# First full version of the two-layer hybrid block (attention and LoRA mixture, run twice) as one hand-scheduled raw kernel: a static work plan, five engine programs, and counted semaphores

A Trainium2 kernel in raw Bass, reviewed for correctness before it was run.

## The reference

~~~python
import numpy as np
import jax
import jax.numpy as jnp
def _softmax(x, axis=-1):
    return jax.nn.softmax(x, axis=axis)
def _gelu(x):
    return jax.nn.gelu(x, approximate=True)
def _silu(x):
    return jax.nn.silu(x)
def _sigmoid(x):
    return jax.nn.sigmoid(x)
def _layernorm(x, axis=-1, eps=1e-05):
    m = jnp.mean(x, axis=axis, keepdims=True)
    v = jnp.var(x, axis=axis, keepdims=True)
    return (x - m) / jnp.sqrt(v + eps)
def _scatter_add(tgt, idx, src, axis=0):
    return tgt.at[idx].add(src)
def _segment_sum(src, seg, n):
    return jax.ops.segment_sum(src, seg, n)
kernel_name = 'mk_hybrid_d1_jaxref_r8_bd0821'
def setup_inputs(seed: int=0):
    np.random.seed(seed)
    _w = jnp.asarray
    def _L0_attn_a_setup():
        import jax, jax.numpy as jnp
        import numpy as np
        N_HEADS = 32
        N_KV_HEADS = 8
        DIM = 512
        HEAD_DIM = DIM // N_HEADS
        N_REP = N_HEADS // N_KV_HEADS
        ROPE_THETA = 10000.0
        def _apply_rope(x):
            seq = x.shape[2]
            hd = x.shape[-1]
            inv_freq = 1.0 / ROPE_THETA ** (jnp.arange(0, hd, 2, dtype=jnp.float32) / hd)
            angles = jnp.arange(seq, dtype=jnp.float32)[:, None] * inv_freq[None, :]
            cos = jnp.cos(angles)[None, None]
            sin = jnp.sin(angles)[None, None]
            x1 = x[..., 0::2]
            x2 = x[..., 1::2]
            r1 = x1 * cos - x2 * sin
            r2 = x1 * sin + x2 * cos
            return jnp.stack([r1, r2], axis=-1).reshape(x.shape)
        key = jax.random.key(seed)
        k1, k2, k3 = jax.random.split(key, 3)
        bs, seq = (1, 256)
        x = jax.random.normal(k1, (bs, seq, DIM), dtype=jnp.float32)
        w_qkv = jax.random.normal(k2, (DIM, HEAD_DIM * (N_HEADS + 2 * N_KV_HEADS)), dtype=jnp.float32) * 0.02
        w_o = jax.random.normal(k3, (N_HEADS * HEAD_DIM, DIM), dtype=jnp.float32) * 0.02
        return {'x': x, 'w_qkv': w_qkv, 'w_o': w_o}
    _L0_attn_a_in = _L0_attn_a_setup()
    def _L0_attn_b_setup():
        import jax, jax.numpy as jnp
        import numpy as np
        DIM = 512
        N_HEADS = 32
        N_KV_HEADS = 8
        HEAD_DIM = DIM // N_HEADS
        N_REP = N_HEADS // N_KV_HEADS
        THETA = 10000.0
        B, S = (4, 128)
        def _rope_cos_sin(seq_len):
            freqs = 1.0 / THETA ** (jnp.arange(0, HEAD_DIM, 2, dtype=jnp.float32) / HEAD_DIM)
            t = jnp.arange(seq_len, dtype=jnp.float32)
            ang = jnp.outer(t, freqs)
            return (jnp.cos(ang), jnp.sin(ang))
        def _apply_rope(x, cos, sin):
            xr = x[..., 0::2]
            xi = x[..., 1::2]
            c = cos[None, :, None, :]
            s = sin[None, :, None, :]
            out_r = xr * c - xi * s
            out_i = xr * s + xi * c
            return jnp.stack([out_r, out_i], axis=-1).reshape(x.shape)
        key = jax.random.key(seed)
        ks = jax.random.split(key, 5)
        sc = 1.0 / np.sqrt(DIM).astype(np.float32)
        x = jax.random.normal(ks[0], (B, S, DIM), jnp.float32)
        wq = jax.random.normal(ks[1], (DIM, N_HEADS * HEAD_DIM), jnp.float32) * sc
        wk = jax.random.normal(ks[2], (DIM, N_KV_HEADS * HEAD_DIM), jnp.float32) * sc
        wv = jax.random.normal(ks[3], (DIM, N_KV_HEADS * HEAD_DIM), jnp.float32) * sc
        wo = jax.random.normal(ks[4], (N_HEADS * HEAD_DIM, DIM), jnp.float32) * sc
        return {'x': x, 'wq': wq, 'wk': wk, 'wv': wv, 'wo': wo}
    _L0_attn_b_in = _L0_attn_b_setup()
    def _L0_ffn_setup():
        import jax, jax.numpy as jnp
        import numpy as np
        B, S, D_IN, D_OUT = (2, 256, 512, 512)
        E, K, R = (8, 2, 16)
        SCALING = 32.0 / 16.0
        key = jax.random.key(seed)
        ks = jax.random.split(key, 6)
        x = jax.random.normal(ks[0], (B, S, D_IN), dtype=jnp.float32)
        gate_w = jax.random.normal(ks[1], (E, D_IN), dtype=jnp.float32) * 0.02
        base_w = jax.random.normal(ks[2], (D_OUT, D_IN), dtype=jnp.float32) * 0.02
        base_b = jax.random.normal(ks[3], (D_OUT,), dtype=jnp.float32) * 0.02
        lora_A = jax.random.normal(ks[4], (E, R, D_IN), dtype=jnp.float32) * 0.02
        lora_B = jax.random.normal(ks[5], (E, D_OUT, R), dtype=jnp.float32) * 0.02
        return {'x': x, 'gate_w': gate_w, 'base_w': base_w, 'base_b': base_b, 'lora_A': lora_A, 'lora_B': lora_B}
    _L0_ffn_in = _L0_ffn_setup()
    _d = {'L0_attn_a_x': _L0_attn_a_in['x'], 'L0_attn_a_w_qkv': _L0_attn_a_in['w_qkv'], 'L0_attn_a_w_o': _L0_attn_a_in['w_o'], 'L0_attn_b_wq': _L0_attn_b_in['wq'], 'L0_attn_b_wk': _L0_attn_b_in['wk'], 'L0_attn_b_wv': _L0_attn_b_in['wv'], 'L0_attn_b_wo': _L0_attn_b_in['wo'], 'L0_ffn_gate_w': _L0_ffn_in['gate_w'], 'L0_ffn_base_w': _L0_ffn_in['base_w'], 'L0_ffn_base_b': _L0_ffn_in['base_b'], 'L0_ffn_lora_A': _L0_ffn_in['lora_A'], 'L0_ffn_lora_B': _L0_ffn_in['lora_B']}
    _x0 = _d['L0_attn_a_x']
    _d['L0_attn_a_x'] = jax.random.normal(jax.random.fold_in(jax.random.key(seed), 1), (8, 256, 512), dtype=_x0.dtype)
    del _x0
    return _d
def reference(L0_attn_a_x, L0_attn_a_w_qkv, L0_attn_a_w_o, L0_attn_b_wq, L0_attn_b_wk, L0_attn_b_wv, L0_attn_b_wo, L0_ffn_gate_w, L0_ffn_base_w, L0_ffn_base_b, L0_ffn_lora_A, L0_ffn_lora_B):
    def _L0_attn_a_ref(x, w_qkv, w_o):
        import jax, jax.numpy as jnp
        import numpy as np
        N_HEADS = 32
        N_KV_HEADS = 8
        DIM = 512
        HEAD_DIM = DIM // N_HEADS
        N_REP = N_HEADS // N_KV_HEADS
        ROPE_THETA = 10000.0
        def _apply_rope(x):
            seq = x.shape[2]
            hd = x.shape[-1]
            inv_freq = 1.0 / ROPE_THETA ** (jnp.arange(0, hd, 2, dtype=jnp.float32) / hd)
            angles = jnp.arange(seq, dtype=jnp.float32)[:, None] * inv_freq[None, :]
            cos = jnp.cos(angles)[None, None]
            sin = jnp.sin(angles)[None, None]
            x1 = x[..., 0::2]
            x2 = x[..., 1::2]
            r1 = x1 * cos - x2 * sin
            r2 = x1 * sin + x2 * cos
            return jnp.stack([r1, r2], axis=-1).reshape(x.shape)
        bs, seq, _ = x.shape
        qkv = x @ w_qkv
        q_sz = N_HEADS * HEAD_DIM
        kv_sz = N_KV_HEADS * HEAD_DIM
        xq = qkv[..., :q_sz].reshape(bs, seq, N_HEADS, HEAD_DIM).transpose(0, 2, 1, 3)
        xk = qkv[..., q_sz:q_sz + kv_sz].reshape(bs, seq, N_KV_HEADS, HEAD_DIM).transpose(0, 2, 1, 3)
        xv = qkv[..., q_sz + kv_sz:].reshape(bs, seq, N_KV_HEADS, HEAD_DIM).transpose(0, 2, 1, 3)
        xq = _apply_rope(xq)
        xk = _apply_rope(xk)
        keys = jnp.repeat(xk, N_REP, axis=1)
        values = jnp.repeat(xv, N_REP, axis=1)
        scale = 1.0 / jnp.sqrt(jnp.float32(HEAD_DIM))
        scores = jnp.einsum('bhsd,bhtd->bhst', xq, keys) * scale
        causal = jnp.tril(jnp.ones((seq, seq), dtype=bool))[None, None]
        scores = jnp.where(causal, scores, -jnp.inf)
        probs = jax.nn.softmax(scores, axis=-1)
        out = jnp.einsum('bhst,bhtd->bhsd', probs, values)
        out = out.transpose(0, 2, 1, 3).reshape(bs, seq, N_HEADS * HEAD_DIM)
        return out @ w_o
    def _L0_attn_b_ref(x, wq, wk, wv, wo):
        import jax, jax.numpy as jnp
        import numpy as np
        DIM = 512
        N_HEADS = 32
        N_KV_HEADS = 8
        HEAD_DIM = DIM // N_HEADS
        N_REP = N_HEADS // N_KV_HEADS
        THETA = 10000.0
        B, S = (4, 128)
        def _rope_cos_sin(seq_len):
            freqs = 1.0 / THETA ** (jnp.arange(0, HEAD_DIM, 2, dtype=jnp.float32) / HEAD_DIM)
            t = jnp.arange(seq_len, dtype=jnp.float32)
            ang = jnp.outer(t, freqs)
            return (jnp.cos(ang), jnp.sin(ang))
        def _apply_rope(x, cos, sin):
            xr = x[..., 0::2]
            xi = x[..., 1::2]
            c = cos[None, :, None, :]
            s = sin[None, :, None, :]
            out_r = xr * c - xi * s
            out_i = xr * s + xi * c
            return jnp.stack([out_r, out_i], axis=-1).reshape(x.shape)
        bsz, seq_len, _ = x.shape
        q = (x @ wq).reshape(bsz, seq_len, N_HEADS, HEAD_DIM)
        k = (x @ wk).reshape(bsz, seq_len, N_KV_HEADS, HEAD_DIM)
        v = (x @ wv).reshape(bsz, seq_len, N_KV_HEADS, HEAD_DIM)
        cos, sin = _rope_cos_sin(seq_len)
        q = _apply_rope(q, cos, sin)
        k = _apply_rope(k, cos, sin)
        k = jnp.repeat(k, N_REP, axis=2)
        v = jnp.repeat(v, N_REP, axis=2)
        scores = jnp.einsum('bqhd,bkhd->bhqk', q, k) / np.float32(np.sqrt(HEAD_DIM))
        mask = jnp.triu(jnp.full((seq_len, seq_len), -jnp.inf, dtype=scores.dtype), k=1)
        scores = scores + mask
        attn = jax.nn.softmax(scores.astype(jnp.float32), axis=-1).astype(q.dtype)
        out = jnp.einsum('bhqk,bkhd->bqhd', attn, v).reshape(bsz, seq_len, N_HEADS * HEAD_DIM)
        return out @ wo
    def _L0_ffn_ref(x, gate_w, base_w, base_b, lora_A, lora_B):
        import jax, jax.numpy as jnp
        import numpy as np
        B, S, D_IN, D_OUT = (2, 256, 512, 512)
        E, K, R = (8, 2, 16)
        SCALING = 32.0 / 16.0
        gate_logits = jnp.einsum('bsd,ed->bse', x, gate_w)
        weights, selected = jax.lax.top_k(gate_logits, K)
        weights = jax.nn.softmax(weights.astype(jnp.float32), axis=2).astype(x.dtype)
        result = jnp.einsum('bsd,od->bso', x, base_w) + base_b
        w_full = jnp.sum(jax.nn.one_hot(selected, E, dtype=x.dtype) * weights[..., None], axis=2)
        low = jnp.einsum('bsd,erd->ebsr', x, lora_A)
        lora_out = jnp.einsum('ebsr,eor,bse->bso', low, lora_B, w_full)
        result = result + SCALING * lora_out
        return result
    x = L0_attn_a_x
    x = x + _L0_attn_a_ref(_layernorm(x, axis=-1), L0_attn_a_w_qkv, L0_attn_a_w_o)
    x = x + _L0_ffn_ref(_layernorm(x, axis=-1), L0_ffn_gate_w, L0_ffn_base_w, L0_ffn_base_b, L0_ffn_lora_A, L0_ffn_lora_B)
    x = x + _L0_attn_b_ref(_layernorm(x, axis=-1), L0_attn_b_wq, L0_attn_b_wk, L0_attn_b_wv, L0_attn_b_wo)
    x = x + _L0_ffn_ref(_layernorm(x, axis=-1), L0_ffn_gate_w, L0_ffn_base_w, L0_ffn_base_b, L0_ffn_lora_A, L0_ffn_lora_B)
    return x
_drawn_inputs = setup_inputs
def setup_inputs(seed=0):
    import zlib
    import numpy as np
    out = dict(_drawn_inputs(seed))
    spreads = {}
    factors = {}
    for name, (base, spread) in spreads.items():
        noise = np.random.default_rng([zlib.crc32(name.encode()), seed]).standard_normal(out[name].shape)
        drawn = base * np.exp(spread * noise) if base else spread * noise
        out[name] = jnp.asarray(drawn.astype(out[name].dtype))
    for name, factor in factors.items():
        out[name] = (out[name] * factor).astype(out[name].dtype)
    return out
~~~

## The kernel

A first version; none has passed the check yet.

The kernel runs layernorm, grouped-query attention, layernorm and a top-2 LoRA mixture, with two sets of attention weights, over eight batches of 256 tokens that stay in SBUF in `X`. `plan()` lays out one software-pipelined order of work items, and each engine but sync walks that list and emits only its own part, so projections of the next batch and the FFN of the previous one fill the gaps of attention. Products with the weights use float32r high and low parts in three passes, and the scores fold the three terms into one contraction of 48 rows. The PSUM banks `T` and `G` rotate through tables built from the plan, and each semaphore raised through `done` counts up by one per call.

~~~python
from contextlib import ExitStack
import concourse.bass as bass
from concourse import mybir
F32 = mybir.dt.float32
F32R = mybir.dt.float32r
BF16 = mybir.dt.bfloat16
U32 = mybir.dt.uint32
ALU = mybir.AluOpType
ACT = mybir.ActivationFunctionType
AX = mybir.AxisListType
P = 128
D = 512
NT = 16
NB = 8
NL = 2
SLOTS = NL * NB
EPS = 1e-5
SCALING = 2.0
def plan():
    prog = []
    def add(*item):
        prog.append(item)
    def pre(s, *names):
        if s < SLOTS:
            for n in names:
                if n in ("aT0", "aT1", "aM0", "aM1"):
                    add(n[:2], 2 * s + int(n[2]))
                elif n == "aL":
                    add("aL", s)
                elif n in ("aS0", "aS1"):
                    for i in range(5):
                        add("aS", 2 * s + int(n[2]), i)
    def post(s, *names):
        if s >= 0:
            for n in names:
                if n in ("fL", "fG", "fW"):
                    add(n, s)
                else:
                    add(n[:2], 2 * s + int(n[2]))
    wk = iter(range(26))
    def weights(n):
        for _ in range(n):
            add("W", next(wk))
    weights(4)
    pre(0, "aL", "aT0", "aM0", "aT1", "aM1", "aS0", "aS1")
    pre(1, "aL", "aT0")
    for s in range(SLOTS + 1):
        for g in range(8):
            u = 8 * s + g
            live = s < SLOTS
            if live:
                add("S", u)
            if g % 2 == 0 and u >= 2:
                if live or g == 0:
                    add("PV", u // 2 - 1)
            if g % 2 == 1 and u >= 3 and (live or g == 1):
                add("OT", (u - 1) // 2 - 1)
            if g == 0:
                pre(s + 1, "aM0", "aT1")
            if g == 1:
                pre(s + 1, "aM1")
            if g == 2:
                post(s - 1, "oT0", "oT1")
                pre(s + 1, "aS0")
            if g == 3:
                post(s - 1, "oM0", "oM1")
            if g == 4:
                post(s - 1, "fL")
                pre(s + 1, "aS1")
            if g == 5:
                post(s - 1, "fT0", "fT1", "fA0")
            if g == 6:
                post(s - 1, "fA1", "fG", "fB0")
                pre(s + 2, "aL")
            if s == 0:
                weights(2 if g < 7 else 0)
            if s in (6, 8) and g in (4, 5, 6, 7):
                weights(1)
            if live:
                add("PT", u, 0)
                add("PT", u, 1)
            if g == 7:
                post(s - 1, "fB1", "fW")
                pre(s + 2, "aT0")
                post(s - 1, "fC0", "fC1")
            if live:
                add("PT", u, 2)
    return prog
def hybrid_block_kernel(nc, x_in, wqa, woa, wqb, wob, wg, wb, wl, bias_in, trig_in, iden_in, idb_in,
                        mask_in, iota_in, out):
    prog = plan()
    tuse, guse, xuse = {}, {}, {}
    tfree, gfree, xfree = [], [], []
    for item in prog:
        k = item[0]
        if k in ("aT", "oT", "fT"):
            tuse[item] = len(tfree)
            tfree.append((k[0] + "l", item[1]))
            xuse[(k[0], item[1])] = len(xfree)
            xfree.append(({"a": "aK", "o": "oM", "f": "fB"}[k[0]], item[1]))
        elif k == "aS":
            tuse[item] = len(tfree)
            n, i = item[1:]
            tfree.append(("kt", n) if i == 0 else (("qa", 2 * n + (i - 2) // 2) if i % 2 == 0 else
                                                  ("qd", 2 * n + (i - 1) // 2)))
        elif k == "PT":
            tuse[item] = len(tfree)
            tfree.append(("p" + "abc"[item[2]], item[1]))
        elif k == "OT":
            tuse[item] = len(tfree)
            tfree.append(("on", item[1]))
        elif k == "fW":
            tuse[item] = len(tfree)
            tfree.append(("wl", item[1]))
        elif k == "aM":
            guse[("aQ", item[1])] = len(gfree)
            gfree.append(("uq", item[1]))
            guse[("aK", item[1])] = len(gfree)
            gfree.append(("av", item[1]))
        elif k == "oM":
            guse[("oM", item[1])] = len(gfree)
            gfree.append(("ox", item[1]))
        elif k == "fA":
            guse[("fA", item[1])] = len(gfree)
            gfree.append(("fg", item[1]))
        elif k == "fB":
            guse[("fB", item[1])] = len(gfree)
            gfree.append(("fx", item[1]))
    with ExitStack() as ctx:
        def sb(name, shape, dt):
            return ctx.enter_context(nc.sbuf_tensor(name, shape, dt))
        def pb(name, shape):
            return ctx.enter_context(nc.psum_tensor(name, shape, F32))
        X = sb("X", [P, NT, D], F32)
        Wst = sb("Wst", [P, 2, 768], F32)
        WQh = sb("WQh", [P, 4, 768], F32R)
        WQl = sb("WQl", [P, 4, 768], F32R)
        WOh = sb("WOh", [P, 4, D], F32R)
        WOl = sb("WOl", [P, 4, D], F32R)
        WGh = sb("WGh", [P, 4, 136], F32R)
        WGl = sb("WGl", [P, 4, 136], F32R)
        WBh = sb("WBh", [P, 4, D], F32R)
        WBl = sb("WBl", [P, 4, D], F32R)
        WLh = sb("WLh", [P, D], F32R)
        WLl = sb("WLl", [P, D], F32R)
        xn = sb("xn", [P, 2, D], F32)
        at = sb("at", [P, 2, D], F32)
        XH = sb("XH", [P, 2, D], F32R)
        XL = sb("XL", [P, 2, D], F32R)
        U1 = sb("U1", [P, 2, 40, 8], F32)
        U2 = sb("U2", [P, 2, 40, 8], F32)
        Sst = sb("Sst", [P, 40, 64], F32R)
        QT = sb("QT", [P, 2, 4, 4, 2, 128], F32R)
        KT = sb("KT", [P, 2, 4, 256], F32R)
        V = sb("V", [P, 2, 2, 8, 32], F32)
        P0 = sb("P0", [P, 4, 128], F32)
        P1 = sb("P1", [P, 4, 256], F32)
        PTs = sb("PTs", [P, 2, 3, 512], F32)
        Os = sb("Os", [P, 512], F32)
        rc = sb("rc", [P, 16], F32)
        nm = sb("nm", [P, 2, 8], F32)
        st6 = sb("st6", [P, 2, 2, 6], F32)
        mv = sb("mv", [P, 2, 2, 2], F32)
        ve = sb("ve", [P, 2, 2], F32)
        rs = sb("rs", [P, 2, 2], F32)
        mh = sb("mh", [P, 2], F32)
        glo = sb("glo", [P, 2, 136], F32)
        mx = sb("mx", [P, 2, 8], F32)
        mi = sb("mi", [P, 2, 8], U32)
        gd = sb("gd", [P, 2], F32)
        gx = sb("gx", [P, 2], F32)
        gn = sb("gn", [P, 2], F32)
        wsel = sb("wsel", [P, 2, 2], F32)
        mif = sb("mif", [P, 2, 2], F32)
        t1 = sb("t1", [P, 2, 8], F32)
        t2 = sb("t2", [P, 2, 8], F32)
        wf = sb("wf", [P, 2, 8], F32)
        lw = sb("lw", [P, 2, 128], F32)
        LH = sb("LH", [P, 256], F32R)
        LL = sb("LL", [P, 256], F32R)
        bias = sb("bias", [P, D], F32)
        trig = sb("trig", [P, 2, 4, 8], F32)
        iden = sb("iden", [P, 128], F32)
        idb = sb("idb", [P, 128], BF16)
        mask = sb("mask", [P, 512], BF16)
        iota = sb("iota", [P, 8], F32)
        S0 = pb("S0", [P, 4, 128])
        S1 = pb("S1", [P, 4, 256])
        T = [pb(f"T{i}", [P, 512]) for i in range(2)]
        O = pb("O", [P, 512])
        G = [pb(f"G{i}", [P, 512]) for i in range(2)]
        sems, made, known = {}, {}, {}
        def sem(name):
            if name not in sems:
                sems[name] = ctx.enter_context(nc.semaphore("s_" + name))
            return sems[name]
        def done(ins, name, n):
            assert made.get(name, 0) == n, (name, n, made.get(name))
            made[name] = n + 1
            ins.then_inc(sem(name), 1)
        def need(e, name, n, step=1):
            v = step * (n + 1)
            if n >= 0 and known.get((id(e), name), 0) < v:
                known[(id(e), name)] = v
                e.wait_ge(sem(name), v)
        def tbank(e, item):
            k = tuse[item]
            if k >= 2:
                need(e, *tfree[k - 2])
            return T[k % 2]
        def tb(item):
            return T[tuse[item] % 2]
        def gbank(e, key):
            k = guse[key]
            if k >= 2:
                need(e, *gfree[k - 2])
            return G[k % 2]
        def gb(key):
            return G[guse[key] % 2]
        def cols(dram, c, n):
            return dram[c * P:(c + 1) * P, 0:n]
        wch = []
        for c in range(4):
            wch.append((cols(wqa, c, 768), WQh[:, c, :], WQl[:, c, :], 768))
        for c in range(4):
            wch.append((cols(woa, c, D), WOh[:, c, :], WOl[:, c, :], D))
        for c in range(4):
            wch.append((cols(wg, c, 136), WGh[:, c, :], WGl[:, c, :], 136))
        for c in range(4):
            wch.append((cols(wb, c, D), WBh[:, c, :], WBl[:, c, :], D))
        wch.append((cols(wl, 0, D), WLh[:, :], WLl[:, :], D))
        for c in range(4):
            wch.append((cols(wqb, c, 768), WQh[:, c, :], WQl[:, c, :], 768))
        for c in range(4):
            wch.append((cols(wob, c, D), WOh[:, c, :], WOl[:, c, :], D))
        wland = [PTs[:, k // 2, :, :].rearrange("p a b -> p (a b)")[:, (k % 2) * 768:(k % 2 + 1) * 768]
                 if k < 4 else Wst[:, k % 2, 0:wch[k][3]] for k in range(len(wch))]
        names = [it[1] for it in prog if it[0] == "W"]
        nw = len(wch)
        assert names[:nw] == list(range(nw))
        def wlanded(e, k):
            if k < 4:
                need(e, f"wf{k}", 0, 16)
            else:
                need(e, f"wd{k % 2}", (k - 4) // 2, 16)
        block = ctx.enter_context(nc.Block())
        @block.sync
        def _(e):
            def load(dst, src, name):
                e.dma_start(dst, src).then_inc(sem(name), 16)
            def xload(b):
                load(X[:, 2 * b:2 * b + 2, :],
                     x_in[256 * b:256 * b + 256, :].rearrange("(t p) d -> p t d", p=P), f"x{b}")
            xload(0)
            load(iden[:, :], iden_in, "c_id")
            load(wland[0], wch[0][0], "wf0")
            load(wland[1], wch[1][0], "wf1")
            load(trig[:, :, :, :].rearrange("p a b c -> p (a b c)"), trig_in, "c_trig")
            load(wland[2], wch[2][0], "wf2")
            load(wland[3], wch[3][0], "wf3")
            load(mask[:, :], mask_in, "c_mask")
            load(idb[:, :], idb_in, "c_idb")
            for b in range(1, NB):
                xload(b)
            load(bias[:, :], bias_in, "c_bias")
            load(iota[:, :], iota_in, "c_iota")
            for k in range(4, nw):
                if k >= 6:
                    need(e, "wlo", k - 2)
                load(wland[k], wch[k][0], f"wd{k % 2}")
            for n in range(NT):
                need(e, "fx", NT + n)
                e.dma_start(out[n * P:(n + 1) * P, :], X[:, n, :]).then_inc(sem("out"), 16)
            e.wait_ge(sem("out"), 16 * NT)
        @block.tensor
        def _(e):
            def front(c, n):
                item = (c + "T", n)
                if c == "o":
                    need(e, "on", 4 * (n // 2) + 3)
                    src = at[:, n % 2, :]
                else:
                    need(e, c + "xn", n)
                    src = xn[:, n % 2, :]
                need(e, "c_id", 0, 16)
                t = tbank(e, item)
                for k in range(4):
                    ins = e.transpose(t[:, k * P:(k + 1) * P], src[:, k * P:(k + 1) * P], iden[:, :])
                done(ins, c + "t", n)
            def proj(c, n, bank, wh, wlo, first=True, last=True):
                k = xuse[(c, n)] % 2
                need(e, c + "h", n)
                need(e, c + "l", n)
                for j in range(4):
                    xh = XH[:, k, j * P:(j + 1) * P]
                    xl = XL[:, k, j * P:(j + 1) * P]
                    e.matmul(bank, xh, wh(j), start=(first and j == 0), stop=False, skip_group_check=True)
                    e.matmul(bank, xh, wlo(j), start=False, stop=False, skip_group_check=True)
                    ins = e.matmul(bank, xl, wh(j), start=False, stop=(last and j == 3),
                                   skip_group_check=True)
                return ins
            def v_aM(n):
                need(e, "wlo", 3 if n < 16 else 20)
                g = gbank(e, ("aQ", n))
                done(proj("a", n, g[:, :], lambda j: WQh[:, j, 0:512], lambda j: WQl[:, j, 0:512]), "aQ", n)
                g = gbank(e, ("aK", n))
                done(proj("a", n, g[:, 0:256], lambda j: WQh[:, j, 512:768], lambda j: WQl[:, j, 512:768]),
                     "aK", n)
            def v_aS(n, i):
                t = tbank(e, ("aS", n, i))
                need(e, "sl", n)
                for j in range(4):
                    h = 32 + 2 * j if i == 0 else (i - 1) * 8 + 2 * j
                    src = Sst[:, h:h + 2, :].rearrange("p a b -> p (a b)").bitcast(F32)
                    ins = e.transpose(t[:, j * P:(j + 1) * P], src, iden[:, :])
                done(ins, "st", 5 * n + i)
            def v_S(u):
                s, g = divmod(u, 8)
                gg, r0 = g // 2, 64 * (g % 2)
                b = s % 2
                need(e, "c_mask", 0, 16)
                need(e, "c_idb", 0, 16)
                for n in (2 * s, 2 * s + 1):
                    need(e, "kt", n)
                    if gg % 2 == 0:
                        need(e, "qd", 2 * n + gg // 2)
                    else:
                        need(e, "qa", 2 * n + gg // 2)
                need(e, "e0", u - 1)
                e.matmul(S0[:, :, :].rearrange("p a b -> p (a b)"), idb[:, :], mask[:, :],
                         start=True, stop=False, skip_group_check=True)
                for j in range(4):
                    ins = e.matmul(S0[:, j, :], QT[r0:r0 + 48, b, gg, j, 0, :], KT[r0:r0 + 48, b, gg, 0:128],
                                   start=False, stop=True, skip_group_check=True)
                done(ins, "s0", u)
                need(e, "e1", u - 1)
                for h in range(2):
                    e.matmul(S1[:, 2 * h:2 * h + 2, 128:256], idb[:, :],
                             mask[:, 0:256].rearrange("p (a b) -> p a b", a=2),
                             start=True, stop=False, skip_group_check=True)
                for j in range(4):
                    ins = e.matmul(S1[:, j, :], QT[r0:r0 + 48, b, gg, j, 1, :], KT[r0:r0 + 48, b, gg, :],
                                   start=False, stop=True, skip_group_check=True)
                done(ins, "s1", u)
            def v_PT(u, i):
                need(e, "e0" if i == 0 else "e1", u)
                t = tbank(e, ("PT", u, i))
                for j in range(4):
                    src = P0[:, j, :] if i == 0 else P1[:, j, (i - 1) * P:i * P]
                    ins = e.transpose(t[:, j * P:(j + 1) * P], src, iden[:, :])
                done(ins, "pt", 3 * u + i)
            def v_PV(p):
                s = p // 4
                for u in (2 * p, 2 * p + 1):
                    for i in "abc":
                        need(e, "p" + i, u)
                need(e, "av", 2 * s + 1)
                need(e, "vinit", 0)
                need(e, "oc", p - 1)
                for u in (2 * p, 2 * p + 1):
                    g, q = u % 8, 64 * (u % 2)
                    e.matmul(O[q:q + 32, :], V[:, s % 2, 0, g, :], PTs[:, u % 2, 0, :],
                             start=True, stop=True, skip_group_check=True)
                    e.matmul(O[q + 32:q + 64, :], V[:, s % 2, 0, g, :], PTs[:, u % 2, 1, :],
                             start=True, stop=False, skip_group_check=True)
                for u in (2 * p, 2 * p + 1):
                    g, q = u % 8, 64 * (u % 2)
                    ins = e.matmul(O[q + 32:q + 64, :], V[:, s % 2, 1, g, :], PTs[:, u % 2, 2, :],
                                   start=False, stop=True, skip_group_check=True)
                done(ins, "pv", p)
            def v_OT(p):
                need(e, "oc", p)
                t = tbank(e, ("OT", p))
                for j in range(4):
                    ins = e.transpose(t[:, j * P:(j + 1) * P], Os[:, j * P:(j + 1) * P], iden[:, :])
                done(ins, "oT", p)
            def v_oM(n):
                need(e, "wlo", 7 if n < 16 else 24)
                g = gbank(e, ("oM", n))
                done(proj("o", n, g[:, :], lambda j: WOh[:, j, :], lambda j: WOl[:, j, :]), "oM", n)
            def v_fA(n):
                need(e, "wlo", 11)
                g = gbank(e, ("fA", n))
                done(proj("f", n, g[:, 0:136], lambda j: WGh[:, j, :], lambda j: WGl[:, j, :]), "fA", n)
            def v_fB(n):
                need(e, "wlo", 15)
                g = gbank(e, ("fB", n))
                done(proj("f", n, g[:, :], lambda j: WBh[:, j, :], lambda j: WBl[:, j, :], last=False),
                     "fB", n)
            def v_fW(s):
                t = tbank(e, ("fW", s))
                for i in range(2):
                    need(e, "lw", 2 * s + i)
                    ins = e.transpose(t[:, i * P:(i + 1) * P], lw[:, i, :], iden[:, :])
                done(ins, "wt", s)
            def v_fC(n):
                need(e, "wlo", 16)
                need(e, "wh", n // 2)
                need(e, "wl", n // 2)
                g = gb(("fB", n))
                i = n % 2
                e.matmul(g[:, :], LH[:, i * P:(i + 1) * P], WLh[:, :], start=False, stop=False,
                         skip_group_check=True)
                e.matmul(g[:, :], LH[:, i * P:(i + 1) * P], WLl[:, :], start=False, stop=False,
                         skip_group_check=True)
                done(e.matmul(g[:, :], LL[:, i * P:(i + 1) * P], WLh[:, :], start=False, stop=True,
                              skip_group_check=True), "fC", n)
            for item in prog:
                k, a = item[0], item[1:]
                if k in ("aT", "oT", "fT"):
                    front(k[0], *a)
                elif k == "aM":
                    v_aM(*a)
                elif k == "aS":
                    v_aS(*a)
                elif k == "S":
                    v_S(*a)
                elif k == "PT":
                    v_PT(*a)
                elif k == "PV":
                    v_PV(*a)
                elif k == "OT":
                    v_OT(*a)
                elif k == "oM":
                    v_oM(*a)
                elif k == "fA":
                    v_fA(*a)
                elif k == "fB":
                    v_fB(*a)
                elif k == "fW":
                    v_fW(*a)
                elif k == "fC":
                    v_fC(*a)
        @block.scalar
        def _(e):
            def copy(dst, src):
                return e.activation(dst, src, ACT.Copy)
            def front_h(c, n):
                k = xuse[(c, n)]
                need(e, c + "t", n)
                if k >= 2:
                    need(e, *xfree[k - 2])
                done(copy(XH[:, k % 2, :], tb((c + "T", n))[:, :]), c + "h", n)
            def s_W(k):
                if k >= nw:
                    return
                wlanded(e, k)
                if 17 <= k < 21:
                    need(e, "aK", 15)
                if 21 <= k:
                    need(e, "oM", 15)
                n = wch[k][3]
                done(copy(wch[k][1], wland[k]), "whi", k)
            def s_aM(n):
                need(e, "uk", n)
                s = n // 2
                if s >= 2:
                    need(e, "pv", 4 * (s - 2) + 3)
                need(e, "vinit", 0)
                done(copy(V[:, s % 2, n % 2, :, 0:16],
                          gb(("aK", n))[:, 128:256].rearrange("p (g d) -> p g d", d=16)), "av", n)
                need(e, "ro", n)
                need(e, "st", 5 * (n - 1) + 4)
                need(e, "sinit", 0)
                for r in range(2):
                    done(copy(Sst[:, 0:32, 32 * r:32 * r + 16].rearrange("p a (h f) -> p h a f", h=2),
                              U1[:, :, 0:32, :]), f"hq{r}", n)
                for r in range(2):
                    done(copy(Sst[:, 32:40, 16 * r:16 * r + 16].rearrange("p a (h f) -> p h a f", h=2),
                              U1[:, :, 32:40, :]), f"hk{r}", n)
            def s_aS(n, i):
                if i in (0, 2, 4):
                    t = tb(("aS", n, i))
                    s, q = divmod(n, 2)
                    need(e, "st", 5 * n + i)
                    if i == 0:
                        if s >= 2:
                            need(e, "s1", 8 * (s - 2) + 7)
                        done(copy(KT[:, s % 2, :, q * P:(q + 1) * P],
                                  t[:, :].rearrange("p (g k) -> p g k", g=4)), "kt", n)
                    else:
                        if s >= 2:
                            need(e, "s1", 8 * (s - 2) + 7)
                        done(copy(QT[:, s % 2, i - 1, :, q, :],
                                  t[:, :].rearrange("p (g k) -> p g k", g=4)), "qa", 2 * n + (i - 2) // 2)
            def s_S(u):
                need(e, "m0", u)
                need(e, "pt", 3 * (u - 1) + 0)
                for j in range(4):
                    ins = e.activation(P0[:, j, :], S0[:, j, :], ACT.Exp, bias=nm[:, u % 2, j:j + 1])
                done(ins, "e0", u)
                need(e, "m1", u)
                need(e, "pt", 3 * (u - 1) + 2)
                for j in range(4):
                    ins = e.activation(P1[:, j, :], S1[:, j, :], ACT.Exp, bias=nm[:, u % 2, 4 + j:5 + j])
                done(ins, "e1", u)
            def s_PT(u, i):
                if i == 1:
                    return
                need(e, "pt", 3 * u + i)
                if u >= 2:
                    need(e, "pv", (u - 2) // 2)
                else:
                    need(e, "wlo", 3)
                done(copy(PTs[:, u % 2, i, :], tb(("PT", u, i))[:, :]), "p" + "abc"[i], u)
            def s_PV(p):
                need(e, "pv", p)
                need(e, "oT", p - 1)
                done(copy(Os[:, :], O[:, :]), "oc", p)
            def s_fA(n):
                need(e, "fA", n)
                need(e, "lw", n - 2)
                done(copy(glo[:, n % 2, :], gb(("fA", n))[:, 0:136]), "fg", n)
            def s_fG(s):
                need(e, "gd", s)
                done(e.activation(gx[:, :], gd[:, :], ACT.Exp), "gx", s)
            def s_fW(s):
                need(e, "wt", s)
                need(e, "fC", 2 * s - 1)
                done(copy(LH[:, :], tb(("fW", s))[:, 0:256]), "wh", s)
            for item in prog:
                k, a = item[0], item[1:]
                if k == "W":
                    s_W(*a)
                elif k in ("aT", "oT", "fT"):
                    front_h(k[0], *a)
                elif k == "aM":
                    s_aM(*a)
                elif k == "aS":
                    s_aS(*a)
                elif k == "S":
                    s_S(*a)
                elif k == "PT":
                    s_PT(*a)
                elif k == "PV":
                    s_PV(*a)
                elif k == "fA":
                    s_fA(*a)
                elif k == "fG":
                    s_fG(*a)
                elif k == "fW":
                    s_fW(*a)
        @block.vector
        def _(e):
            def front_l(c, n):
                k = xuse[(c, n)]
                need(e, c + "h", n)
                if k >= 2:
                    need(e, *xfree[k - 2])
                done(e.tensor_tensor(XL[:, k % 2, :], tb((c + "T", n))[:, :], XH[:, k % 2, :].bitcast(F32),
                                     ALU.subtract), c + "l", n)
            def v_W(k):
                if k >= nw:
                    return
                need(e, "whi", k)
                if 17 <= k < 21:
                    need(e, "aK", 15)
                if 21 <= k:
                    need(e, "oM", 15)
                done(e.tensor_tensor(wch[k][2], wland[k], wch[k][1].bitcast(F32), ALU.subtract), "wlo", k)
            def ln(c, s):
                w = 0 if c == "a" else 1
                if c == "a":
                    if s < NB:
                        need(e, f"x{s}", 0, 16)
                    else:
                        need(e, "fx", 2 * (s - NB) + 1)
                else:
                    need(e, "ox", 2 * s + 1)
                for i in range(2):
                    t = (2 * s + i) % NT
                    done(e.bn_stats(st6[:, w, i, :], X[:, t, :]), "nb" + c, 2 * s + i)
                for i in range(2):
                    need(e, "nb" + c, 2 * s + i)
                    done(e.bn_aggr(mv[:, w, i, :], st6[:, w, i, :]), "ng" + c, 2 * s + i)
                need(e, "ng" + c, 2 * s + 1)
                need(e, "np" + c, s - 1)
                done(e.tensor_scalar(ve[:, w, :], mv[:, w, :, 1], EPS, None, ALU.add), "ne" + c, s)
                need(e, "np" + c, s)
                for i in range(2):
                    n = 2 * s + i
                    t = n % NT
                    need(e, lnfree[(c, s)][0], lnfree[(c, s)][1] + i)
                    done(e.tensor_scalar(xn[:, i, :], X[:, t, :], mv[:, w, i, 0:1], rs[:, w, i:i + 1],
                                         ALU.subtract, ALU.mult), c + "xn", n)
            lnfree, last = {}, None
            for it in prog:
                if it[0] in ("aL", "fL"):
                    lnfree[(it[0][0], it[1])] = (last[0] + "t", 2 * last[1]) if last else ("at", -2)
                    last = (it[0][0], it[1])
            def v_aM(n):
                q = n % 2
                need(e, "c_trig", 0, 16)
                need(e, "aQ", n)
                need(e, "hk1", n - 1)
                need(e, "lk", n - 1)
                g = gb(("aQ", n))[:, :].rearrange("p (h a f) -> p h a f", h=2, f=8)
                def tr(i, h):
                    return trig[:, q, i, :].unsqueeze(1).unsqueeze(1).to_broadcast([P, 2, h, 8])
                e.tensor_tensor(U1[:, :, 0:32, :], g, tr(0, 32), ALU.mult)
                done(e.tensor_tensor(U2[:, :, 0:32, :], g, tr(1, 32), ALU.mult), "uq", n)
                need(e, "aK", n)
                g = gb(("aK", n))[:, 0:128].rearrange("p (h a f) -> p h a f", h=2, f=8)
                e.tensor_tensor(U1[:, :, 32:40, :], g, tr(2, 8), ALU.mult)
                done(e.tensor_tensor(U2[:, :, 32:40, :], g, tr(3, 8), ALU.mult), "uk", n)
                need(e, "uk", n)
                e.tensor_tensor(U1[:, 0, :, :], U1[:, 0, :, :], U2[:, 1, :, :], ALU.subtract)
                done(e.tensor_tensor(U1[:, 1, :, :], U1[:, 1, :, :], U2[:, 0, :, :], ALU.add), "ro", n)
                need(e, "ro", n)
                need(e, "hq0", n)
                done(e.tensor_tensor(Sst[:, 0:32, 16:32].rearrange("p a (h f) -> p h a f", h=2),
                                     U1[:, :, 0:32, :],
                                     Sst[:, 0:32, 0:16].rearrange("p a (h f) -> p h a f", h=2).bitcast(F32),
                                     ALU.subtract), "lq", n)
                need(e, "hk0", n)
                need(e, "hk1", n)
                done(e.tensor_tensor(Sst[:, 32:40, 32:48].rearrange("p a (h f) -> p h a f", h=2),
                                     U1[:, :, 32:40, :],
                                     Sst[:, 32:40, 0:16].rearrange("p a (h f) -> p h a f", h=2).bitcast(F32),
                                     ALU.subtract), "lk", n)
                need(e, "lq", n)
                need(e, "lk", n)
            def v_aS(n, i):
                if i in (1, 3):
                    t = tb(("aS", n, i))
                    s, q = divmod(n, 2)
                    need(e, "st", 5 * n + i)
                    if s >= 2:
                        need(e, "s1", 8 * (s - 2) + 7)
                    done(e.tensor_copy(QT[:, s % 2, i - 1, :, q, :],
                                       t[:, :].rearrange("p (g k) -> p g k", g=4)), "qd", 2 * n + (i - 1) // 2)
            def v_S(u):
                need(e, "s0", u)
                need(e, "e1", u - 2)
                done(e.tensor_reduce(nm[:, u % 2, 0:4], S0[:, :, :], AX.X, ALU.max, negate=True), "m0", u)
                need(e, "s1", u)
                done(e.tensor_reduce(nm[:, u % 2, 4:8], S1[:, :, :], AX.X, ALU.max, negate=True), "m1", u)
            def v_PT(u, i):
                if i != 1:
                    return
                need(e, "pt", 3 * u + i)
                if u >= 2:
                    need(e, "pv", (u - 2) // 2)
                else:
                    need(e, "wlo", 3)
                done(e.tensor_copy(PTs[:, u % 2, i, :], tb(("PT", u, i))[:, :]), "pb", u)
            def v_OT(p):
                s, gg = divmod(p, 4)
                need(e, "oT", p)
                need(e, "ot", 2 * s - 1)
                t = tb(("OT", p))[:, :].rearrange("p (j a q d) -> p j a q d", j=4, a=2, q=2)
                need(e, "on", p - 1)
                done(e.reciprocal(rc[:, :].rearrange("p (j a q) -> p j a q", j=4, a=2), t[:, :, :, :, 16]),
                     "rc", p)
                need(e, "rc", p)
                for q in range(2):
                    dst = at[:, q, gg * 128:(gg + 1) * 128].rearrange("p (a j d) -> p j a d", a=2, j=4)
                    rb = rc[:, :].rearrange("p (j a q) -> p j a q", j=4, a=2)[:, :, :, q]
                    ins = e.tensor_tensor(dst, t[:, :, :, q, 0:16],
                                          rb.unsqueeze(3).to_broadcast([P, 4, 2, 16]), ALU.mult)
                done(ins, "on", p)
            def v_oM(n):
                t = n % NT
                need(e, "oM", n)
                done(e.tensor_tensor(X[:, t, :], gb(("oM", n))[:, :], X[:, t, :], ALU.add), "ox", n)
            def v_fG(s):
                need(e, "c_iota", 0, 16)
                for i in range(2):
                    n = 2 * s + i
                    need(e, "fg", n)
                    lg = glo[:, i, 128:136]
                    done(e.max(mx[:, i, :], lg), "mx", n)
                for i in range(2):
                    n = 2 * s + i
                    need(e, "mx", n)
                    done(e.max_index(mi[:, i, :], mx[:, i, :], glo[:, i, 128:136]), "mi", n)
                need(e, "gx", s - 1)
                done(e.tensor_tensor(gd[:, :], mx[:, :, 1], mx[:, :, 0], ALU.subtract), "gd", s)
                need(e, "mi", 2 * s + 1)
                done(e.tensor_copy(mif[:, :, :], mi[:, :, 0:2]), "mif", s)
                need(e, "gx", s)
                done(e.tensor_scalar(gn[:, :], gx[:, :], 1.0, None, ALU.add), "gn", s)
                need(e, "gn", s)
                done(e.reciprocal(wsel[:, :, 0], gn[:, :]), "w0", s)
                need(e, "w0", s)
                done(e.tensor_tensor(wsel[:, :, 1], gx[:, :], wsel[:, :, 0], ALU.mult), "w1", s)
                need(e, "w1", s)
                need(e, "mif", s)
                for i in range(2):
                    n = 2 * s + i
                    done(e.tensor_scalar(t1[:, i, :], iota[:, :], mif[:, i, 0:1], wsel[:, i, 0:1],
                                         ALU.is_equal, ALU.mult), "ta", n)
                    done(e.tensor_scalar(t2[:, i, :], iota[:, :], mif[:, i, 1:2], wsel[:, i, 1:2],
                                         ALU.is_equal, ALU.mult), "tb", n)
                need(e, "tb", 2 * s + 1)
                done(e.tensor_tensor(wf[:, :, :], t1[:, :, :], t2[:, :, :], ALU.add), "wf", s)
                need(e, "wf", s)
                need(e, "wt", s - 1)
                for i in range(2):
                    n = 2 * s + i
                    done(e.scalar_tensor_tensor(
                        lw[:, i, :].rearrange("p (a r) -> p a r", r=16),
                        glo[:, i, 0:128].rearrange("p (a r) -> p a r", r=16), SCALING,
                        wf[:, i, :].unsqueeze(2).to_broadcast([P, 8, 16]), ALU.mult, ALU.mult), "lw", n)
            def v_fW(s):
                need(e, "wh", s)
                need(e, "fC", 2 * s - 1)
                done(e.tensor_tensor(LL[:, :], tb(("fW", s))[:, 0:256], LH[:, :].bitcast(F32), ALU.subtract),
                     "wl", s)
            def v_fC(n):
                t = n % NT
                need(e, "fC", n)
                need(e, "xb", n)
                done(e.tensor_tensor(X[:, t, :], gb(("fB", n))[:, :], X[:, t, :], ALU.add), "fx", n)
            done(e.memset(Sst[:, :, :].bitcast(F32), 0.0), "sinit", 0)
            done(e.memset(V[:, :, :, :, :], 0.0), "vz", 0)
            need(e, "vz", 0)
            done(e.memset(V[:, :, :, :, 16:17], 1.0), "vinit", 0)
            for item in prog:
                k, a = item[0], item[1:]
                if k == "W":
                    v_W(*a)
                elif k in ("aL", "fL"):
                    ln(k[0], *a)
                elif k in ("aT", "oT", "fT"):
                    front_l(k[0], *a)
                elif k == "aM":
                    v_aM(*a)
                elif k == "aS":
                    v_aS(*a)
                elif k == "S":
                    v_S(*a)
                elif k == "PT":
                    v_PT(*a)
                elif k == "OT":
                    v_OT(*a)
                elif k == "oM":
                    v_oM(*a)
                elif k == "fG":
                    v_fG(*a)
                elif k == "fW":
                    v_fW(*a)
                elif k == "fC":
                    v_fC(*a)
        @block.gpsimd
        def _(e):
            done(e.memset(mh[:, :], -0.5), "mh", 0)
            need(e, "mh", 0)
            def power(c, s):
                w = 0 if c == "a" else 1
                need(e, "ne" + c, s)
                need(e, c + "xn", 2 * s - 1)
                done(e.tensor_tensor(rs[:, w, :], ve[:, w, :], mh[:, :], ALU.pow), "np" + c, s)
            def addbias(s):
                need(e, "c_bias", 0, 16)
                need(e, "fxn", 2 * s + 1)
                for i in range(2):
                    t = (2 * s + i) % NT
                    done(e.tensor_tensor(X[:, t, :], X[:, t, :], bias[:, :], ALU.add), "xb", 2 * s + i)
            for item in prog:
                if item[0] in ("aL", "fL"):
                    power(item[0][0], item[1])
                if item[0] == "fL":
                    addbias(item[1])
_IN = ["x", "wqa", "woa", "wqb", "wob", "wg", "wb", "wl", "bias", "trig", "iden", "idb", "mask", "iota"]
def kernel(L0_attn_a_x, L0_attn_a_w_qkv, L0_attn_a_w_o, L0_attn_b_wq, L0_attn_b_wk, L0_attn_b_wv,
           L0_attn_b_wo, L0_ffn_gate_w, L0_ffn_base_w, L0_ffn_base_b, L0_ffn_lora_A, L0_ffn_lora_B):
    import ml_dtypes
    import numpy as np
    import concourse.bacc as bacc
    from concourse.bass_utils import run_bass_kernel_spmd
    def lay(w):
        w = np.asarray(w)
        q = w[:, 0:512].reshape(512, 4, 2, 4, 8, 2).transpose(0, 5, 1, 3, 2, 4).reshape(512, 512)
        k = w[:, 512:640].reshape(512, 8, 8, 2).transpose(0, 3, 1, 2).reshape(512, 128)
        return np.ascontiguousarray(np.concatenate([q, k, w[:, 640:768]], axis=1))
    f = np.float32
    freq = f(1.0) / f(10000.0) ** (np.arange(0, 16, 2, dtype=f) / f(16))
    ang = np.arange(256, dtype=f)[:, None] * freq[None, :]
    c, s = np.cos(ang).astype(f), np.sin(ang).astype(f)
    trig = np.stack([c * f(0.25), s * f(0.25), c, s], axis=1).reshape(2, 128, 4, 8).transpose(1, 0, 2, 3)
    tri = np.where(np.arange(128)[None, :] > np.arange(128)[:, None], f(-1e30), f(0))
    arrays = {
        "x": np.ascontiguousarray(np.asarray(L0_attn_a_x).reshape(2048, 512)),
        "wqa": lay(L0_attn_a_w_qkv),
        "woa": np.ascontiguousarray(L0_attn_a_w_o),
        "wqb": lay(np.concatenate([np.asarray(L0_attn_b_wq), np.asarray(L0_attn_b_wk),
                                   np.asarray(L0_attn_b_wv)], axis=1)),
        "wob": np.ascontiguousarray(L0_attn_b_wo),
        "wg": np.ascontiguousarray(np.concatenate([np.asarray(L0_ffn_lora_A).reshape(128, 512).T,
                                                   np.asarray(L0_ffn_gate_w).T], axis=1)),
        "wb": np.ascontiguousarray(np.asarray(L0_ffn_base_w).T),
        "wl": np.ascontiguousarray(np.asarray(L0_ffn_lora_B).transpose(0, 2, 1).reshape(128, 512)),
        "bias": np.ascontiguousarray(np.broadcast_to(np.asarray(L0_ffn_base_b)[None, :], (128, 512))),
        "trig": np.ascontiguousarray(trig.reshape(128, 64)),
        "iden": np.eye(128, dtype=f),
        "idb": np.eye(128).astype(ml_dtypes.bfloat16),
        "mask": np.ascontiguousarray(np.tile(tri, (1, 4)).astype(ml_dtypes.bfloat16)),
        "iota": np.ascontiguousarray(np.broadcast_to(np.arange(8, dtype=f)[None, :], (128, 8))),
    }
    nc = bacc.Bacc("TRN2", target_bir_lowering=False, num_devices=1)
    args = [nc.dram_tensor("in_" + n, arrays[n].shape, mybir.dt.from_np(arrays[n].dtype),
                           kind="ExternalInput").ap() for n in _IN]
    out = nc.dram_tensor("out_0", (2048, 512), F32, kind="ExternalOutput").ap()
    hybrid_block_kernel(nc, *args, out)
    r = run_bass_kernel_spmd(nc, [{"in_" + n: a for n, a in arrays.items()}], core_ids=[0])
    return r.results[0]["out_0"].reshape(8, 256, 512)
~~~

## The check

The check is the build for the chip, then a run in the instruction-level simulator with its race detector on. The run must end, and the outputs must be finite and agree with the reference within bounds. The ways it can end:

A. it passes
B. a data race: two accesses to the same memory (SBUF, PSUM or DRAM) that nothing orders, a PSUM bank conflict among them
C. a semaphore race: a wait that different increments can meet, or an increment or clear that is not ordered with a wait and can change what the wait sees
D. deadlock or hang: instructions wait on each other for ever, whether the build finds the cycle, the simulator stops, or the run times out
E. NaN or inf turns up in an output or on the way
F. wrong values: finite, but they differ from the reference by more than the check allows
G. a read of memory that was never written or still holds another tile's data, or an access out of bounds
H. the build refuses the kernel: no space, an operand or instruction that the hardware rules do not allow, or a check of the builder such as low-precision accumulation
I. the chip stops the program with an error

## The review, before the run

**Semaphore producers against waits (greatest risk).** Every `need` name must have a `done` or a DMA's `then_inc` somewhere.
- `v_aS` on the tensor engine has `need(e, "sl", n)`. For n = 0 this is a wait for `s_sl` ≥ 1.
- No engine increments `sl`. The computed names `c + "l"` give only `al`, `ol` and `fl`.
- Vector `v_aM` ends with `need(e, "lq", n)` and `need(e, "lk", n)`, with no instruction after them to signal `sl`.
- The tensor engine therefore stops at its first `aS` item, after `aM` 1.

**Single `Sst` buffer against program order.** This cycle exists even if `sl` were signalled.
- The prologue order is `aM0, aT1, aM1, aS0, aS1`.
- Scalar `s_aM(1)` does `need(e, "st", 5 * (n - 1) + 4)`, so it waits for `st` ≥ 5, which means all five transposes of `aS` 0.
- T-bank uses are `aT` 0 and 1 as uses 0 and 1, then `aS` (0,0) to (0,4) as uses 2 to 6.
- `aS` (0,2) is use 4, so it waits on `tfree[2] = ("kt", 0)`.
- Scalar makes `kt` 0 in `s_aS(0,0)`, which comes after `s_aM(1)` in its stream. Scalar waits for tensor and tensor waits for scalar.
- Vector also stops, at `need(e, "hq0", 1)` in `v_aM(1)`.

**Weight schedule.** `wch` holds 4+4+4+4+1 = 17 first-layer chunks (0 to 16), then `wqb` as 17–20 and `wob` as 21–24.
- `plan()` emits 4 chunks up front and 14 during s = 0, so chunk 17 falls at s = 0, g = 6.
- `s_W(17)` needs `aK` 15, which the tensor engine makes only at s = 6, g = 1. Scalar would block there for good.
- Chunk 21 falls at s = 6, g = 7 and needs `oM` 15, made at s = 8, g = 3.
- The assertion on `names[:nw]` checks order only, so it passes.

**What runs before the stop.**
- `XH`/`XL`: the scalar copy waits for `at`, vector subtracts after `ah`, and `proj` waits for both. Reuse is held by `xfree`. Safe.
- `G`: `aQ` 1 waits for `uq` 0 and `aK` 1 for `av` 0. The scalar V copy follows `uk`, so the two readers of that bank are ordered.
- First weights: they land in `PTs` under `wf0`–`wf3`. Scalar waits for landing, vector for `whi`, and tensor for `wlo` 3.
- `U1`/`U2`: vector waits for `uk` and `ro` before its own rereads, and the next trip waits for `hk1` and `lk`.
- `Sst` and `V` initial writes are waited on through `sinit`, `vz` and `vinit`.
- `rs`: gpsimd waits for `ne`, and vector waits for `np`. Ordered.

**Space and shapes.**
- SBUF is about 210,944 bytes per partition against about 212,992 usable by the Trainium skill's SBUF page. It is tight but fits.
- PSUM is 1 + 2 + 2 + 1 + 2 = 8 banks. There are about 100 semaphores.
- Each matmul output stays within 512 fp32 in one bank. O slices start at 0, 32, 64 and 96.
- The 48-row float32r contractions starting at partition 64 are the operand least sure to be accepted.

**Numerics and layout.** Query columns hold high, low, high and key columns hold high, high, low, so 48 rows give the three wanted products. The S1 mask matmul clears the bank's bits and writes only columns 128–255. The later `start=False` matmuls then overwrite columns 0–127 and add on the rest, as the skill's PSUM page describes.

**Least trust:** the handover of `Sst` from `aM` to `aS`, where `sl` has no producer and the `st`/`kt` waits form a cycle.

Chances: A 1%, B 2%, C 1%, D 89%, E 0.5%, F 0.5%, G 1%, H 4.5%, I 0.5%.

Forecast: D.

## The result

The version deadlocked.

~~~text
DeadlockException: Deadlock detected!
simulate(): machine quiescent with 51 timeline(s) still parked — deadlock:
  core 0 I-11188: parked on SemWait { wait: SyncWait { sync_type: semaphore, id: 170, ant_name: Some("s_hq0"), wait_mode: sem_ge_imm, wait_value: Some(2), wait_reg: None }, receive_overhead_ns: 7 }
  core 0 I-11190: parked on DeviceAcquire { device: Engine { engine: DVE, component: WAIT_STAGE }, role: OTHER, parts: DeviceParts { mask: 65535, mode: 0 } }
  core 0 I-14531: parked on SemWait { wait: SyncWait { sync_type: semaphore, id: 181, ant_name: Some("s_nea"), wait_mode: sem_ge_imm, wait_value: Some(2), wait_reg: None }, receive_overhead_ns: 8 }
  core 0 I-212: parked on DeviceAcquire { device: Engine { engine: PE, component: WAIT_STAGE }, role: OTHER, parts: DeviceParts { mask: 65535, mode: 0 } }
  core 0 I-212: parked on SemWait { wait: SyncWait { sync_type: semaphore, id: 131, ant_name: Some("s_sl"), wait_mode: sem_ge_imm, wait_value: Some(1), wait_reg: None }, receive_overhead_ns: 29 }
  core 0 I-213: parked on DeviceAcquire { device: Engine { engine: PE, component: WAIT_STAGE }, role: OTHER, parts: DeviceParts { mask: 65535, mode: 0 } }
  core 0 I-214: parked on DeviceAcquire { device: Engine { engine: PE, component: WAIT_STAGE }, role: OTHER, parts: DeviceParts { mask: 65535, mode: 0 } }
  core 0 I-215: parked on DeviceAcquire { device: Engine { engine: PE, component: WAIT_STAGE }, role: OTHER, parts: DeviceParts { mask: 65535, mode: 0 } }
  core 0 I-216: parked on DeviceAcquire { device: Engine { engine: PE, component: WAIT_STAGE }, role: OTHER, parts: DeviceParts { mask: 65535, mode: 0 } }
  core 0 I-217: parked on DeviceAcquire { device: Engine { engine: PE, component: WAIT_STAGE }, role: OTHER, parts: DeviceParts { mask: 65535, mode: 0 } }
  core 0 I-218: parked on DeviceAcquire { device: Engine { engine: PE, component: WAIT_STAGE }, role: OTHER, parts: DeviceParts { mask: 65535, mode: 0 } }
  core 0 I-219: parked on DeviceAcquire { device: Engine { engine: PE, component: WAIT_STAGE }, role: OTHER, parts: DeviceParts { mask: 65535, mode: 0 } }
  core 0 I-227: parked on DeviceAcquire { device: Engine { engine: PE, component: WAIT_STAGE }, role: OTHER, parts: Device
~~~

## The repair

A later version passed the same check. Against the failing version:

~~~diff
--- before.py
+++ after.py
@@ -23,7 +23,7 @@
     def pre(s, *names):
         if s < SLOTS:
             for n in names:
-                if n in ("aT0", "aT1", "aM0", "aM1"):
+                if n[:2] in ("aT", "aM", "aR", "aH"):
                     add(n[:2], 2 * s + int(n[2]))
                 elif n == "aL":
                     add("aL", s)
@@ -37,12 +37,12 @@
                     add(n, s)
                 else:
                     add(n[:2], 2 * s + int(n[2]))
-    wk = iter(range(26))
+    wk = iter(range(25))
     def weights(n):
         for _ in range(n):
             add("W", next(wk))
     weights(4)
-    pre(0, "aL", "aT0", "aM0", "aT1", "aM1", "aS0", "aS1")
+    pre(0, "aL", "aT0", "aM0", "aR0", "aT1", "aH0", "aM1", "aR1", "aS0", "aH1", "aS1")
     pre(1, "aL", "aT0")
     for s in range(SLOTS + 1):
         for g in range(8):
@@ -56,13 +56,14 @@
             if g % 2 == 1 and u >= 3 and (live or g == 1):
                 add("OT", (u - 1) // 2 - 1)
             if g == 0:
-                pre(s + 1, "aM0", "aT1")
+                pre(s + 1, "aM0", "aR0", "aT1", "aH0")
             if g == 1:
-                pre(s + 1, "aM1")
+                pre(s + 1, "aM1", "aR1")
             if g == 2:
                 post(s - 1, "oT0", "oT1")
                 pre(s + 1, "aS0")
             if g == 3:
+                pre(s + 1, "aH1")
                 post(s - 1, "oM0", "oM1")
             if g == 4:
                 post(s - 1, "fL")
@@ -73,7 +74,7 @@
                 post(s - 1, "fA1", "fG", "fB0")
                 pre(s + 2, "aL")
             if s == 0:
-                weights(2 if g < 7 else 0)
+                weights((2, 2, 2, 2, 2, 2, 1, 0)[g])
             if s in (6, 8) and g in (4, 5, 6, 7):
                 weights(1)
             if live:
@@ -308,7 +309,8 @@
                      "aK", n)
             def v_aS(n, i):
                 t = tbank(e, ("aS", n, i))
-                need(e, "sl", n)
+                for name in ("hq1", "lq", "lk"):
+                    need(e, name, n)
                 for j in range(4):
                     h = 32 + 2 * j if i == 0 else (i - 1) * 8 + 2 * j
                     src = Sst[:, h:h + 2, :].rearrange("p a b -> p (a b)").bitcast(F32)
@@ -451,7 +453,7 @@
                     need(e, "oM", 15)
                 n = wch[k][3]
                 done(copy(wch[k][1], wland[k]), "whi", k)
-            def s_aM(n):
+            def s_aR(n):
                 need(e, "uk", n)
                 s = n // 2
                 if s >= 2:
@@ -459,6 +461,7 @@
                 need(e, "vinit", 0)
                 done(copy(V[:, s % 2, n % 2, :, 0:16],
                           gb(("aK", n))[:, 128:256].rearrange("p (g d) -> p g d", d=16)), "av", n)
+            def s_aH(n):
                 need(e, "ro", n)
                 need(e, "st", 5 * (n - 1) + 4)
                 need(e, "sinit", 0)
@@ -524,8 +527,10 @@
                     s_W(*a)
                 elif k in ("aT", "oT", "fT"):
                     front_h(k[0], *a)
-                elif k == "aM":
-                    s_aM(*a)
+                elif k == "aR":
+                    s_aR(*a)
+                elif k == "aH":
+                    s_aH(*a)
                 elif k == "aS":
                     s_aS(*a)
                 elif k == "S":
@@ -588,7 +593,7 @@
                 if it[0] in ("aL", "fL"):
                     lnfree[(it[0][0], it[1])] = (last[0] + "t", 2 * last[1]) if last else ("at", -2)
                     last = (it[0][0], it[1])
-            def v_aM(n):
+            def v_aR(n):
                 q = n % 2
                 need(e, "c_trig", 0, 16)
                 need(e, "aQ", n)
@@ -606,6 +611,7 @@
                 need(e, "uk", n)
                 e.tensor_tensor(U1[:, 0, :, :], U1[:, 0, :, :], U2[:, 1, :, :], ALU.subtract)
                 done(e.tensor_tensor(U1[:, 1, :, :], U1[:, 1, :, :], U2[:, 0, :, :], ALU.add), "ro", n)
+            def v_aH(n):
                 need(e, "ro", n)
                 need(e, "hq0", n)
                 done(e.tensor_tensor(Sst[:, 0:32, 16:32].rearrange("p a (h f) -> p h a f", h=2),
@@ -724,8 +730,10 @@
                     ln(k[0], *a)
                 elif k in ("aT", "oT", "fT"):
                     front_l(k[0], *a)
-                elif k == "aM":
-                    v_aM(*a)
+                elif k == "aR":
+                    v_aR(*a)
+                elif k == "aH":
+                    v_aH(*a)
                 elif k == "aS":
                     v_aS(*a)
                 elif k == "S":
~~~

## Which parts matter

Each of these was run through the same check:

- only the part of the repair at lines 26 to 40 (from `if n in ("aT0", "aT1", "aM0", "aM1"):`) of the failing version: was refused by the build ("StopIteration:  /   line 805, in kernel: hybrid_block_kernel(nc, *args, out) /   line 91, in hybrid_block_kernel: prog = plan()")
- the repair without its part at lines 45 to 61 (from `pre(0, "aL", "aT0", "aM0", "aT1", "aM1", "aS0", "aS1")`) of the failing version: was refused by the build ("AssertionError: ('hq0', 3, None) /   line 436, in hybrid_block_kernel: @block.scalar /   line 533, in _: s_aH(*a)")
- the repair without its part at lines 66 to 76 (from `post(s - 1, "oM0", "oM1")`) of the failing version: was refused by the build ("StopIteration:  /   line 812, in kernel: hybrid_block_kernel(nc, *args, out) /   line 91, in hybrid_block_kernel: prog = plan()")
- only the part of the repair at lines 45 to 61 (from `pre(0, "aL", "aT0", "aM0", "aT1", "aM1", "aS0", "aS1")`) of the failing version: deadlocked, as before
- only the part of the repair at lines 66 to 76 (from `post(s - 1, "oM0", "oM1")`) of the failing version: deadlocked, as before
- only the part of the repair at lines 591 to 728 (from `def v_aM(n):`) of the failing version: deadlocked, as before

## Why

**The first stop.** In `v_aS` the tensor engine has `need(e, "sl", n)`. For n = 0, `v = step * (n + 1)` gives 1, so it waits for `s_sl` ≥ 1. No `done` in the kernel makes that name: the computed names `c + "l"` are only `al`, `ol` and `fl`. The message shows this wait: I-212 parked on `s_sl` with `wait_value: Some(1)`, and the PE instructions behind it parked for the engine's wait stage.

**The other printed waits.**
- The prologue order is `"aL", "aT0", "aM0", "aT1", "aM1", "aS0", "aS1"`, then `aL` of slot 1.
- Scalar reaches `s_aM(1)` before any `aS` item. It signals `av` 1, then needs `st` at `5 * (n - 1) + 4`, which is a value of 5. It gets there only when tensor has finished `aS` (0,4). That park is not in the truncated text.
- `hq0` 1 stands after that wait in `s_aM(1)`. Vector, in `v_aM(1)`, therefore parks on `s_hq0` ≥ 2, as printed.
- `nea` 1 is made by vector in `ln("a", 1)`, which stands after `aM1`. Gpsimd's `power("a", 1)` therefore parks on `s_nea` ≥ 2, as printed.

**A cycle under it.** Supplying `sl` alone would not be enough, by the code. `aT` 0 and 1 are T-bank uses 0 and 1, and `aS` (0,0) to (0,4) are uses 2 to 6.
- Use 4, `aS` (0,2), waits for `("kt", 0)`. Scalar makes it in `s_aS(0,0)`, which stands after `s_aM(1)`.
- `s_aM(1)` waits for `st` ≥ 5, which tensor makes at use 6, after use 4.
- So scalar waits for tensor and tensor for scalar. The loop repeats the order: `aM1` at g = 1, `aS0` at g = 2.

**A later one in the weights.** Four chunks up front and fourteen in s = 0 put chunk 17 at s = 0, g = 6. `s_W(17)` needs `aK` 15, which tensor makes at s = 6, g = 1. Tensor cannot get there: `PT` (6,2) needs the bank freed by `pa` 6, and scalar makes `pa` 6 after `W` 17. Chunk 21 at s = 6, g = 7 likewise needs `oM` 15 from s = 8, g = 3.

**What the repair does.**
- `for name in ("hq1", "lq", "lk"):` replaces `sl`. `lq` follows `hq0`, and `lk` follows `hk0` and `hk1`, so the three cover every write of `Sst` for that tile. This orders the data; it does not merely silence the wait.
- Scalar's and vector's `aM` work is split into `aR` (V copy, rotary) and `aH` (filling `Sst`). `aH1` moves after `aS0`, in the prologue and at g = 3, which breaks the cycle on the single `Sst`.
- `weights((2, 2, 2, 2, 2, 2, 1, 0)[g])` ends s = 0 at chunk 16. Chunks 17–20 then fall at s = 6, g = 4–7, and 21–24 at s = 8, g = 4–7, after their producers.
- `range(25)` only fits the count. Chunk 25 was already dropped by `if k >= nw:`.

**What the part runs show.** The weight schedule alone still deadlocked, so it is not the only fault. In that run `aH1` was also added, but the old `pre` ignores that name. The prologue part alone changes nothing for the same reason. The vector part alone also deadlocked, but by the code for another reason as well: the plan then emits no `aR` or `aH`, so vector emits no `uq` or `uk`. The two `StopIteration` results come from `range(25)` meeting 26 requests. The `('hq0', 3, None)` assertion comes from the first `aH` being n = 3. These three builds show only that the parts depend on each other.

**Not settled.** No run shown changes the `sl` line alone, the `aM` split alone, or leaves out only the weight change. That the cycle and chunk 17 would each deadlock by themselves rests on the code (not run).

## On a chip

Yes, by the code it would hang on a chip: the tensor engine waits on a semaphore that no instruction increments, and the other engines wait behind it. The Trainium skill's page on debugging hangs names an unsatisfiable set of semaphore waits as a cause of kernel hangs; no chip run is shown.

## The review in hindsight

The review was right, and the deciding step was to ask of every `need` name whether some `done` or a DMA's `then_inc` makes it: "No engine increments `sl`." It also ruled out the computed names, which is where a false match could have hidden. The message bears out two of its details: PE parked on `s_sl` ≥ 1, and vector stopped at `need(e, "hq0", 1)`.

It then went on past the first stop. Counting T-bank uses against the prologue order gave the `st`/`kt` cycle, and counting weight chunks per group gave the wait of chunk 17 on `aK` 15. The repair changes both places, though no run isolates either. Its one operand doubt, the 48-row contractions starting at partition 64, did not materialise: the passing version keeps those matmuls.

## What to carry to other kernels

In a hand-synchronised kernel, list every semaphore name that is waited on and find the line that increments it, computed names included; a builder assertion placed only on the producer side will not notice a name that nobody makes. Then write each engine's stream in plan order, and for every wait check that its producer does not stand behind a wait, direct or through other engines, on something the waiter does later in its own stream, above all where a single staging buffer is filled for item n + 1 before item n is drained. Do the same count for work spread over a schedule, such as weight reloads. A deadlock report shows where the engines stopped first, so look for further cycles behind it before calling one repaired line enough.
